# Top-2 gated mixture of three-layer experts with RMS-normalised gating

A Trainium2 kernel in Tile, and a series of changes to it. Each change is traced through the code, then its result is given.

The kernel routes 4096 tokens of width 256 to two of eight experts each and adds the weighted results into the output rows. `squares` fills `ss`, TensorE transposes and gate matmuls work in the eight PSUM banks `PB`, and one-hot matmuls turn slot ranks into row indices (`idxA` for the first `F` tiles, `idxR` for the others). Tiles of 128 rows are gathered by indirect DMA on the GpSimd queue and grouped into units of one to four tiles. For the large units, `Fast`, `Wide` and `Duo` compute the layers as seven block products, with block sums and differences from VectorE and copies and Relu on ScalarE. Tile derives the semaphores from the order in which the code accesses its buffers, and a few manual dependencies are added.

## The inputs

The reference program's inputs, by name, type and shape:

~~~text
x: float32 [64, 64, 256]
cond_256: float32 [64, 64]
L0_cond_rms_w: float32 [256]
L0_cond_wg_W: float32 [256, 8]
L0_cond_wg_b: float32 [8]
L0_cond_gg_W: float32 [64, 8]
L0_cond_gg_b: float32 [8]
L0_cond_W1: float32 [8, 256, 512]
L0_cond_b1: float32 [8, 512]
L0_cond_W2: float32 [8, 512, 512]
L0_cond_b2: float32 [8, 512]
L0_cond_W3: float32 [8, 512, 256]
L0_cond_b3: float32 [8, 256]
~~~

## The kernel

This version passes the check below. Parts that the changes do not touch are left out, as marked.

~~~python
from contextlib import ExitStack
import numpy as np
import concourse.bass as bass
import concourse.tile as tile
from concourse import mybir
from concourse.bass import ts
from concourse.masks import make_identity
from concourse._compat import with_exitstack
F32 = mybir.dt.float32
F16 = mybir.dt.float16
I32 = mybir.dt.int32
AF = mybir.ActivationFunctionType
ALU = mybir.AluOpType
AX = mybir.AxisListType
EPS = 1e-6
BIG = 3.0e38
CU = 4
SHAPES = [
    (5, 6, (125, 120, 117, 112, 96, 88, 77, 68)),
    (5, 5, (127, 124, 123, 116, 113, 108, 95, 86)),
    (6, 3, (128, 126, 121, 119, 116, 109, 96, 93)),
    (7, 4, (118, 96, 94, 91, 87, 79, 74, 70)),
# ... lines 23 to 63 left out
):
    nc = tc.nc
    V = nc.vector
    P = 128
    B, S, H = x.shape
    G = cond.shape[1]
    E, _, M = W1.shape
    NT = B * S
    NI = NT // P
    TPB = 4
    NG = NI // TPB
    HC = H // P
    MC = M // P
    REP = P // B
    TOPK = 2
    NA = 8
    GA = NA // TPB
    NB = NI - NA
    BT = 128
    SQ = 32
    NPAIR = NT * TOPK
    F = E - 1
    NREST = (NPAIR - max(0, TOPK - E + F) * BT + E * (BT - 1)) // BT
    NSURE = (NPAIR - F * BT) // BT
    NQ = (NSURE - 3 * E) // 4
    NP = (NSURE - E - 4 * NQ) // 2
    KN = 3
    NQT = min(q for q, _, _ in SHAPES)
    NS = len(SHAPES)
    RING, RING2 = 3, 4
    SLOTS = 4
    FULL, HALF, ONE = SLOTS * BT // CU, 2 * BT // CU, BT // CU
    M2, HB = M // 2, MC // 2
    GC = 16
    NCH = TOPK * NI // GC
# ... lines 99 to 104 left out
    const = ctx.enter_context(tc.tile_pool(name="const", bufs=1))
    wall = ctx.enter_context(tc.tile_pool(name="wall", bufs=1))
    psum = ctx.enter_context(tc.tile_pool(name="psum", bufs=1, space=bass.MemoryType.PSUM))
    PB = [psum.tile([P, 512], F32, tag=f"pb{k}", name=f"pb{k}") for k in range(8)]
    def buf(pool, shape, name, dt=F32):
        return pool.tile(shape, dt, tag=name, name=name)
    rings = {}
    def ring(pool, shape, tag, bufs, b, dt=F32):
        if tag not in rings:
            rings[tag] = [buf(pool, shape, f"{tag}_{k}", dt) for k in range(bufs)]
        return rings[tag][b % bufs]
    rwT = const.tile([P, HC], F32, name="rwT")
    wg_in = const.tile([P, HC, E], F32, name="wg_in")
    cond_sb = const.tile([B, G], F32, name="cond_sb")
    gg_sb = const.tile([G + 2, E], F32, name="gg_sb")
    vecs = const.tile([2 * E * MC, P], F32, name="vecs")
    b3_sb = const.tile([P, E, H], F32, name="b3_sb")
    w1r = [wall.tile([P, HC, M], F32, name=f"w1r{k}") for k in range(RING)]
    w2r = [wall.tile([P, MC, M], F32, name=f"w2r{k}") for k in range(RING2)]
    w3r = [wall.tile([P, MC, H], F32, name=f"w3r{k}") for k in range(RING)]
    big = wall.tile([P, NG - GA, TPB, H], F32, name="big")
    bigf = big.rearrange("p j k h -> p (j k h)")
    hid = [wall.tile([P, MC, SLOTS * BT], F32, name=f"hid{k}") for k in range(2)]
    ident = const.tile([P, P], F32, name="ident")
# ... lines 129 to 132 left out
    ones = const.tile([P, P], F32, name="ones")
    V.memset(ones, 1.0)
    ones16 = const.tile([P, P], F16, name="ones16")
    V.memset(ones16, 1.0)
    tri = const.tile([P, P], F16, name="tri")
# ... lines 138 to 140 left out
    ntri = const.tile([P, P], F16, name="ntri")
# ... lines 142 to 145 left out
    fresh = const.tile([P, NB, E], F32, name="fresh")
    V.memset(fresh, 0.0)
    V.memset(fresh[:, :, 0:1], -BIG)
    iotx = const.tile([P, P, GC], F16, name="iotx")
    nc.gpsimd.iota(iotx, [[1, P], [0, GC]], base=0, channel_multiplier=0, allow_small_or_imprecise_dtypes=True)
    iot = const.tile([P, 1], F32, name="iot")
    nc.gpsimd.iota(iot, [[0, 1]], base=0, channel_multiplier=1, allow_small_or_imprecise_dtypes=True)
    KE = KN * E
    eidx = const.tile([P, E], F32, name="eidx")
    nc.gpsimd.iota(eidx, [[1, E]], base=0, channel_multiplier=0, allow_small_or_imprecise_dtypes=True)
    firsts = const.tile([P, E], F32, name="firsts")
    nc.gpsimd.memset(firsts, float(BT))
    nc.gpsimd.memset(firsts[:, F:E], 0.0)
    shp = const.tile([P, NS, E + 2], F32, name="shp")
    known = [
        [*(E * w for w in ws), p + 9 * sum(w > 3 * FULL // 4 for w in ws) + 81 * q, NS - k]
        for k, (q, p, ws) in enumerate(SHAPES)
    ]
    each = np.ascontiguousarray(np.broadcast_to(np.array(known, np.float32), (P, NS, E + 2)))
    nc.gpsimd.dma_start(shp, nc.inline_tensor(each, name="shapes").ap())
    whole = const.tile([P, GC, NREST], F16, name="whole")
    OFFA = NT // 2 - 4
    assert OFFA % NI >= NA
    toka = const.tile([P, NA], F32, name="toka")
    nc.gpsimd.iota(toka, [[1, NA]], base=-OFFA, channel_multiplier=NI, allow_small_or_imprecise_dtypes=True)
    idxA = const.tile([P, E], I32, name="idxA")
    idxR = const.tile([P, NREST], I32, name="idxR")
    ebt = const.tile([P, 1], I32, name="ebt")
    nex = const.tile([P, 1], I32, name="nex")
    shut = const.tile([P, 1], F32, name="shut")
    vT = const.tile([P, 2, E, MC], F32, name="vT")
    xin = [big[:, j % (NG - GA)] for j in range(NG)]
    def load_x(j, n=1):
        k = j % (NG - GA)
        nc.sync.dma_start(
            big[:, k : k + n], xr[:, j * TPB : (j + n) * TPB, :].rearrange("p (j k) h -> p j k h", j=n)
        )
    gx = ctx.enter_context(tc.tile_pool(name="gx", bufs=1))
    def t2(name, n, dt=F32):
        return buf(gx, [P, n], name, dt)
    def t3(name, n):
        return buf(gx, [P, n, E], name)
    def te(name, dt=F32):
        return buf(gx, [P, E], name, dt)
    cw8B = t3("cw8B", NI)
    warm, ggate, epsb = te("warm"), te("ggate"), buf(gx, [P, 1], "epsb")
    wg_sb = buf(gx, [P, HC, 32], "wg_sb")
    condT = buf(gx, [G + 2, B, REP], "condT")
    ss = t2("ss", NI)
    graw = t3("graw", NI)
    gTf = buf(gx, [P, SLOTS * H], "gTs")
    gTs = gTf[:, 0 : TPB * P]
    ohA = buf(gx, [P, P, GC], "hotA", F16)
    sqs = {"A": buf(gx, [P, H], "sqA", F16), "V": buf(gx, [P, H], "sqV", F16)}
    TB = [PB[k] for k in (0, 1, 2, 5, 4)]
    def squares(i, eng):
        xi = xin[i // TPB][:, i % TPB, :]
        if eng == "A":
            nc.scalar.activation(sqs[eng], xi, AF.Square, accum_out=ss[:, i : i + 1])
        else:
            V.tensor_tensor_reduce(sqs[eng], xi, xi, 1.0, 0.0, ALU.mult, ALU.add, ss[:, i : i + 1])
    def turn(j, c, n, eng, bank):
        turn_pe(j, c, bank)
        turn_copy(n, eng, bank)
    def turn_pe(j, c, bank, ks=range(TPB)):
        for k in ks:
            nc.tensor.transpose(TB[bank][:, ts(k, P)], xin[j][:, k, ts(c, P)], ident)
    def turned(n):
        return hid[1 - n // 4][:, n % 4] if n < 8 else (qs[0] + mixA[2:])[n - 8]
    def turn_copy(n, eng, bank):
        tp, xTc = TB[bank], turned(n)
        if eng == "V":
            V.tensor_copy(xTc, tp)
        else:
            nc.scalar.copy(xTc, tp)
    def gates(c, bufs):
        for q, n in enumerate(bufs):
            nc.tensor.matmul(
                PB[3][32 * q : 32 * q + 32, :],
                lhsT=wg_sb[:, c, :],
                rhs=turned(n),
                start=c == 0,
                stop=c == HC - 1,
            )
    HT = TPB * P // 2
    def gates_2(bufs, bank, order):
        for q, c in order:
            for h in range(2):
                r = 32 * (2 * q + h)
                nc.tensor.matmul(
                    bank[r : r + 32, 0:HT],
                    lhsT=wg_sb[:, c, :],
                    rhs=turned(bufs[q][c])[:, ts(h, HT)],
                    start=c == 0,
                    stop=c == HC - 1,
                )
    def upright_2(dst):
        gtp = dst[:, 0:HT].rearrange("p (k r) -> p k r", k=2)
        for k in range(2):
            nc.tensor.transpose(gtp[:, k], gTs[:, ts(k, P)], ident)
        return gtp.rearrange("p k (q e) -> p q k e", q=4)[:, :, :, 0:E]
    def upright(bank):
        gtp = bank.rearrange("p (k r) -> p k r", k=TPB)
        for k in range(TPB):
            nc.tensor.transpose(gtp[:, k], gTs[:, ts(k, P)], ident)
        return gtp.rearrange("p k (q e) -> p q k e", q=TPB)[:, :, :, 0:E]
# ... lines 252 to 260 left out
    def busy(n):
        one = nc.const_aps.tensor(1.0, [P, P], F32)
        for _ in range(n):
            nc.tensor.matmul(PB[3][:, 0:P], lhsT=one, rhs=one, start=True, stop=True)
        nc.tensor.matmul(PB[3][:, 0 : P // 2], lhsT=one, rhs=one[:, 0 : P // 2], start=True, stop=True)
    class Part:
# ... lines 267 to 350 left out
        def totals(self):
            at = self.inc[:, 0 : 1 + E * self.n : self.n]
            nc.tensor.matmul(self.tot, lhsT=ones16, rhs=at, start=True, stop=True)
        def pick(self, dst):
            self.pick_all()
            self.pick_sum(dst)
        def pick_all(self):
            V.tensor_tensor(self.pre, self.slot.unsqueeze(1).to_broadcast([P, TOPK, E, self.n]), self.ohe, ALU.mult)
        def pick_sum(self, dst):
            with nc.allow_low_precision(reason="one term of the sum is not 0, and ranks are exact"):
                V.tensor_reduce(dst, self.pre.rearrange("p k e i -> p k i e"), AX.X, ALU.add)
# ... lines 362 to 364 left out
        def weights(self):
            den, d2 = self.t["den"], self.t["d2"]
            V.tensor_reduce(den, self.w, AX.X, ALU.add)
            V.reciprocal(den, den)
            V.tensor_tensor(d2, d2, den, ALU.mult)
        def first_of(self, eng):
            eng.tensor_tensor(
                self.cw8, self.ohe[:, 0].rearrange("p e i -> p i e"), self.over_e(self.t["den"]), ALU.mult
            )
        def spread(self, cwd, cw8, i0, eng=nc.gpsimd, queue=nc.gpsimd):
            eng.tensor_tensor(self.w, self.ohe[:, 1].rearrange("p e i -> p i e"), self.over_e(self.t["d2"]), ALU.mult)
            eng.tensor_tensor(self.cw8, self.cw8, self.w, ALU.add)
# ... lines 377 to 381 left out
    sa, sb = t2("sa", NREST), t2("sb", NREST)
    fills, loads, fetches, fetched = [], [], [], []
    def load_weights(e, parts=(0, 1, 2)):
        for k in parts:
            dst, src = (
                (w1r[e % RING], W1[e].rearrange("(p c) m -> p c m", c=HC)),
                (w2r[e % RING2], W2[e].rearrange("(c p) n -> p c n", p=P)),
                (w3r[e % RING], W3[e].rearrange("(c p) h -> p c h", p=P)),
            )[k]
            loads.append(nc.sync.dma_start(dst, src))
    squares_late = []
    left = [NA + i for i in (0, 1, 4, 5, 2, 3, 6, 7)] + list(range(NA + 8, NI))
    def some(n):
        for _ in range(n):
            squares(left.pop(0), "V")
    def first_part():
        rw2 = gTs[0:HC, 0:P]
        load_x(0)
        nc.scalar.dma_start(wg_in, wg_W.rearrange("(c p) e -> p c e", p=P))
        load_x(1)
        nc.scalar.dma_start(rw2, rms_w.rearrange("(c p) -> c p", c=HC))
        load_x(2)
        nc.scalar.dma_start(gg_sb[0:G, :], gg_W)
        for j in range(3, NG - GA):
            load_x(j)
        nc.scalar.sqrt(warm, ones[:, 0:E])
        V.memset(epsb, H * EPS)
        V.memset(wg_sb, 0.0)
        V.memset(condT[G : G + 2, :, :], 1.0)
        V.memset(cw8B, 0.0)
        for k in range(3):
            V.memset(ring(run, [P, H], "xg", 3, k), 0.0)
        V.memset(cgR, 0.0)
        busy(8)
        rwp, cps, gps = PB[7][:, P : P + HC], PB[7][0:G, 2 * P : 2 * P + B], PB[7][:, 3 * P : 3 * P + E]
        for i in (2, 3):
            squares(i, "A")
        for i in (0, 1):
            squares(i, "V")
        turn(0, 0, 0, "V", 0)
        turn(0, 1, 1, "A", 1)
        squares(TPB + 2, "A")
        nc.tensor.transpose(rwp, rw2, ident[:HC, :HC])
        V.tensor_copy(rwT, rwp)
        V.scalar_tensor_tensor(
            wg_sb[:, :, 0:E], wg_in, float(H) ** 0.5, rwT.unsqueeze(2).to_broadcast([P, HC, E]), ALU.mult, ALU.mult
        )
        squares(TPB, "V")
        turn(1, 0, 2, "V", 2)
        squares(TPB + 1, "V")
        turn(1, 1, 3, "A", 3)
        squares(TPB + 3, "A")
        for j in range(NG - GA, NG):
            load_x(j)
        nc.sync.dma_start(vecs[0 : E * MC, :], b1.rearrange("e (c p) -> (e c) p", p=P))
        nc.sync.dma_start(vecs[E * MC : 2 * E * MC, :], b2.rearrange("e (c p) -> (e c) p", p=P))
        load_weights(0, (0, 1))
        gates_2(((0, 1), (2, 3)), PB[3], ((0, 0), (0, 1), (1, 0), (1, 1)))
        nc.tensor.transpose(cps, cond_sb, ident[:B, :B])
        pA.norm(True)
        nc.gpsimd.dma_start(cwdA.rearrange("(p i) e -> p i e", p=P)[:, NA:NI, :], cw8B[:, NA:NI, :])
        nc.scalar.copy(gTs[:, 0:HT], PB[3][:, 0:HT])
        nc.scalar.copy(condT[0:G], cps.unsqueeze(2).to_broadcast([G, B, REP]))
        turn_pe(GA, 0, 0)
# ... lines 446 to 466 left out
        )
        turn_copy(6, "A", 1)
        turn(GA + 3, 1, 7, "A", 2)
        gates(0, range(4))
        j0 = GA + 4
        pA.exps()
        for _ in range(2):
            squares(left.pop(0), "A")
        V.scalar_tensor_tensor(
            pA.slot, pA.inc[:, 1:].rearrange("p (e i) -> p e i", e=E), -1.0, pA.along(pA.adj), ALU.add, ALU.add
        )
        pA.pick(lo16A.rearrange("p (k i) -> p k i", k=TOPK))
        tabA = PB[7][:, 0:E]
        GH = GC // 4
        for g0 in range(0, GC, GH):
            hs = slice(g0, g0 + GH)
            V.tensor_tensor(
                ohA[:, :, hs], iotx[:, :, hs], lo16A[:, hs].unsqueeze(1).to_broadcast([P, P, GH]), ALU.is_equal
            )
            for g in range(g0, g0 + GH):
                nc.tensor.matmul(tabA, lhsT=ohA[:, :, g], rhs=mvA[:, g, :], start=(g == 0), stop=(g == GC - 1))
            if g0 + GH < GC:
                turn_pe(j0, 0, 3, [g0 // GH])
        pA.totals()
        turn_pe(j0, 0, 3, [TPB - 1])
        turn_copy(8, "A", 3)
        V.tensor_scalar(sa[:, 0:E], tabA, 0.0, float(NT), ALU.is_equal, ALU.mult)
        V.scalar_tensor_tensor(idxA, tabA, float(OFFA), sa[:, 0:E], ALU.add, ALU.add)
        V.tensor_copy(totA1, pA.tot)
        some(3)
    def other_loads():
        sent = nc.gpsimd.memset(shut, 0.0)
        load_weights(1, (0,))
        tc.add_manual_dep(
            loads[2].ins,
            sent.ins.name,
            mybir.DependencyInfo(mybir.DependencyClass.Sync, mybir.DependencyReason.DATA),
            reason="the first tile's rows are asked for first",
        )
        load_weights(0, (2,))
        load_weights(1, (1,))
        load_weights(2, (0,))
        nc.sync.dma_start(b3_sb[:, 0:2], b3[0:2].unsqueeze(0).to_broadcast([P, 2, H]))
        load_weights(1, (2,))
        load_weights(2, (1,))
    def second_part():
        j0 = GA + 4
        vps = PB[6][:, 384 : 384 + 2 * E * MC]
        gates(1, range(4, 8))
        nc.scalar.copy(gTs, PB[3])
        turn_pe(j0, 1, 0)
        turn_pe(j0 + 1, 0, 4)
        turn_copy(9, "A", 0)
        turn_copy(10, "V", 4)
        pA.weights()
        raw = upright(PB[2])
        nc.scalar.copy(graw[:, NA : NA + 4 * TPB, :].rearrange("p (q k) e -> p q k e", q=4), raw)
        turn_pe(j0 + 1, 1, 1)
        turn_copy(11, "A", 1)
        nc.tensor.transpose(vps, vecs, ident[: 2 * E * MC, : 2 * E * MC])
        V.tensor_copy(vT.rearrange("p l e c -> p (l e c)"), vps)
        gates_2(((8, 9), (10, 11)), PB[7], ((0, 0), (1, 0)))
        squares(left.pop(), "A")
        squares(left.pop(), "A")
        transpose_x(0)
        squares(left.pop(), "A")
        gates_2(((8, 9), (10, 11)), PB[7], ((0, 1), (1, 1)))
        squares_late.extend((left.pop(), left.pop()))
        some(6)
    def third_part():
        nc.scalar.copy(gTs[:, 0:HT], PB[7][:, 0:HT])
        some(len(left))
    def last_upright():
        nc.scalar.copy(
            graw[:, NA + 4 * TPB : NI, :].rearrange("p (q k) e -> p q k e", q=4), upright_2(PB[6])
        )
        V.memset(pB.same[:, :, 0:1], 0.0)
        pB.norm(False)
    mms, placed, spread_high = [], [], []
    def table(n=TOPK * NI):
        while mms and mms[0][2] < n:
            lo, hi, g = mms.pop(0)
            nc.tensor.matmul(PB[7][:, 0:NREST], lhsT=lo, rhs=hi, start=(g == 0), stop=(g == TOPK * NI - 1))
    def rest():
        more, mm, base, offs, nbf = (te(a) for a in ("more", "mm", "base", "offs", "nbf"))
        nb_i, ints, fl = te("nb_i", I32), buf(gx, [P, 4, E], "ints", I32), t3("fl", 4)
        names = ("zero", "pair", "last", "q16", "key", "keys", "code_e", "odds", "quads", "baseA")
        zero, pair, last, q16, key, keys, code_e, odds, quads, baseA = (te(a) for a in names)
# ... lines 555 to 563 left out
        place, turn_e = t2("place", 1), t2("turn_e", 1)
        placed.append(place)
        flat = pin.rearrange("p a k e -> p a (k e)")
        parts, into, owner = (flat[:, k] for k in range(3))
# ... lines 568 to 667 left out
        LW, HW = P * GC // 2, NREST * GC // 2
# ... lines 669 to 723 left out
    run = ctx.enter_context(tc.tile_pool(name="run", bufs=1))
    ww, cgs = {}, {}
    adds = []
    def shapes():
# ... lines 728 to 731 left out
        for q, p, ws in SHAPES:
            arm = [(4 * i, FULL) for i in range(q)]
            b = 4 * q + 2 * p
            for w in ws:
                arm.append((b, w))
                b += (w + ONE - 1) // ONE
            yield arm + [(4 * q + 2 * i, HALF) for i in range(p)]
    ARMS = list(shapes())
    plan = ARMS[0][0:NQT]
    def width(u):
        return BT if u < F else CU * plan[u - F][1]
    def size(u):
        return (width(u) + BT - 1) // BT
    def paired(u):
        return size(u) > 1
    def tiles(u):
        b = u if u < F else F + plan[u - F][0]
        return list(range(b, b + size(u)))
    def turn_of(u, k):
        return (u if u < F else F + sum(size(v) for v in range(F, u))) + k
    def within(u, k):
        return slice(k * BT, min(k * BT + BT, width(u)))
    def slots(u):
        n = size(u)
        s0 = 0 if n > 2 else u * n % SLOTS
        return slice(s0, s0 + n)
    def index(b):
        return idxA[:, b : b + 1] if b < F else idxR[:, b - F : b - F + 1]
    def fetch(dst, src, b):
        return nc.gpsimd.indirect_dma_start(
            out=dst,
            out_offset=None,
            in_=src,
            in_offset=bass.IndirectOffsetOnAxis(ap=index(b), axis=0),
            bounds_check=NT - 1,
            oob_is_err=False,
        )
    xgE = buf(run, [P, max(SLOTS * H, NI * NREST // 2)], "xgE")
    tokw = xgE[:, 0 : NI * NREST // 2].bitcast(F16).rearrange("p (i t) -> p i t", i=NI)
    xgR = [
        xgE[:, 0 : SLOTS * H].rearrange("p (s h) -> p s h", h=H),
        bigf[:, NG * TPB * H - GA * TPB * H - SLOTS * H :].rearrange("p (s h) -> p s h", h=H),
    ]
    def gather(b):
        fetches.append(fetch(ring(run, [P, H], "xg", 3, b), xrows, b))
    def gather_unit(u):
        for k, b in enumerate(tiles(u)):
            fetches.append(fetch(xgR[(u - F) % 2][:, k], xrows, b))
    NCG = 16
    cgR = buf(run, [P, NCG, E], "cg")
    def gather_cw(u):
        for k, b in enumerate(tiles(u)):
            cg = cgs[b] = cgR[:, turn_of(u, k) % NCG]
            fetch(cg, (cwdA if b < F else cwdR)[:, :], b)
    xT = buf(run, [P, HC, SLOTS, BT], "xT")
    shs = gTf.rearrange("p (s k f) -> p s k f", s=SLOTS, k=P // SQ)
    scr = [tc.dram_tile([SLOTS * P // SQ, P, HC * SQ], F32, name=f"scr{k}") for k in range(3)]
    def passing(u):
        return scr[u % 3][0 : len(tiles(u)) * P // SQ]
    def stow(u):
        nc.sync.dma_start(
            passing(u).rearrange("q r f -> r q f"),
            xgR[(u - F) % 2][:, 0 : size(u)].rearrange("r s (g f) -> r (s g) f", g=P // SQ),
        )
    def shuffle(u):
# ... lines 797 to 800 left out
    def transpose_x(u):
        bs, w, s0 = tiles(u), len(tiles(u)), slots(u).start
        if u > F:
            for k in range(w):
                V.transpose(
                    xT[:, :, s0 + k, :].rearrange("p c (b k) -> p k c b", b=SQ),
                    shs[:, s0 + k].rearrange("p k (a c) -> p k c a", a=SQ),
                )
            return
        for c in range(HC):
            g = ring(run, [P, H], "xg", 3, u)
            nc.tensor.transpose(PB[4][:, ts(c, BT)], g.rearrange("p (r c) -> p c r", c=HC)[:, c], ident)
        nc.scalar.copy(xT[:, :, s0, :], PB[4][:, 0 : HC * BT].rearrange("p (c t) -> p c t", c=HC))
# ... lines 814 to 838 left out
    UEA = [[PB[0], PB[1], PB[2]], [PB[4], PB[7], PB[3]]]
# ... lines 840 to 853 left out
    QUEUES = {mybir.EngineType.SP: nc.sync, mybir.EngineType.Activation: nc.scalar}
# ... lines 855 to 860 left out
    def stream_3(u, engine=mybir.EngineType.Activation):
        e = expert(u, engine)
        QUEUES[engine].dma_start(w3r[u % RING], W3[e].rearrange("e (c p) h -> p (e c) h", p=P))
    def streams(u, end):
        for _ in one_by_one(u, end):
            pass
# ... lines 867 to 883 left out
    def scales(u):
        for k, b in enumerate(tiles(u)):
            cw = ring(run, [P, 1], "cw", 8, turn_of(u, k))
            nc.scalar.copy(cw, cgs[b][:, expert(u, mybir.EngineType.Activation)])
            cgs[b] = cw
    def scaled(u, eng="V"):
        cws = []
        if u >= F:
# ... lines 892 to 904 left out
        ww[u].append(cws)
    def scaled_onto(u, k, old):
        b = tiles(u)[k]
        cw = cgs.pop(b)
        bc = ring(run, [P, H], "bc", 4, turn_of(u, k))
        b3e = b3_sb[:, expert(u, mybir.EngineType.DVE)].rearrange("p e h -> p (e h)")
        if old is None:
            V.tensor_scalar(bc, b3e, cw, None, ALU.mult)
        else:
            V.scalar_tensor_tensor(bc, b3e, cw, old, ALU.mult, ALU.add)
        ww[u][4][k] = (cw, bc)
# ... lines 916 to 939 left out
    class Fast:
# ... lines 941 to 948 left out
        def tall(self, t):
            return t.rearrange("p (c t) -> p c t", c=HB)
        def src(self, i, j):
            c = slice(i * self.k, (i + 1) * self.k)
            if self.l:
                return hid[0][:, c, j * self.w : (j + 1) * self.w]
            i0 = slots(self.u).start * BT + j * self.w
            return xT[:, c].rearrange("p c s t -> p c (s t)")[:, :, i0 : i0 + self.w]
        def dst(self, i, j):
            return hid[self.l][:, i * HB : (i + 1) * HB, j * self.w : (j + 1) * self.w]
        def blocks(self):
# ... lines 960 to 964 left out
            return [w1[:, 0:n, 0:M2], w1[:, n:HC, 0:M2], w1[:, n:HC, M2:M]] + s1
        def fold(self):
            a11, a12, a22, s1_, s2_, s3_, s4_ = self.blocks()
            if self.l:
                a21 = ww[self.u][2][:, 0:HB, M2:M]
            else:
                a21 = ww[self.u][0][:, 0 : HC // 2, M2:M]
            V.tensor_tensor(s1_, a21, a22, ALU.add)
            yield
            V.tensor_tensor(s2_, s1_, a11, ALU.subtract)
            yield
            V.tensor_tensor(s3_, a11, a21, ALU.subtract)
            yield
            V.tensor_tensor(s4_, a12, s2_, ALU.subtract)
            yield
# ... lines 980 to 989 left out
        def mix(self, k):
            t, b = self.t, self.src
            d, x, y = ((0, b(0, 1), b(0, 0)), (1, b(1, 1), t[0]), (2, b(1, 1), b(0, 1)), (3, b(1, 0), t[1]))[k - 1]
            V.tensor_tensor(t[d], x, y, ALU.subtract)
        def p(self, k):
            a11, a12, a22, s1_, s2_, s3_, s4_ = self.blocks()
            t, b = self.t, self.src
            bank, w, x, new = {
                1: (self.U, a11, b(0, 0), True),
                2: (self.A, a12, b(1, 0), not self.seeded),
                3: (self.X, s4_, b(1, 1), False),
                4: (self.U, a22, t[3], False),
                5: (self.X, s1_, t[0], True),
                6: (self.U, s2_, t[1], False),
                7: (self.U, s3_, t[2], False),
            }[k]
            for n in range(HB):
                for c in range(self.k):
                    nc.tensor.matmul(
                        bank[:, ts(n, self.w)],
                        lhsT=w[:, c, ts(n, P)],
                        rhs=x[:, c],
                        start=new and n == 0 and c == 0,
                        stop=n == HB - 1 and c == self.k - 1,
                        skip_group_check=True,
                    )
            if k == 1 and self.seeded:
                nc.scalar.copy(self.A, self.U)
            elif k in (1, 5, 6):
                nc.scalar.copy(self.q[(1, 6, 5).index(k)], self.tall(self.X if k == 5 else self.U))
        def c11(self):
            if self.seeded:
                for n in range(HB):
                    self.relu(n, self.dst(0, 0)[:, n], self.tall(self.A)[:, n])
                return
            x = self.dst(0, 0)
            V.tensor_tensor(x, self.tall(self.A), self.q[0], ALU.add)
            if self.l:
                self.r11()
        def r11(self):
            x = self.dst(0, 0)
            for n in range(HB):
                self.relu(n, x[:, n], x[:, n])
        def c12(self):
            V.tensor_tensor(self.dst(0, 1), self.tall(self.X), self.q[1], ALU.add)
        def c22(self):
            V.tensor_tensor(self.dst(1, 1), self.tall(self.U), self.q[2], ALU.add)
# ... lines 1037 to 1051 left out
        def r2(self):
            for n in range(HB):
                x = self.dst(1, 0)[:, n]
                self.relu(HB + n, x, x)
        def relu(self, n, out, src):
            nc.scalar.activation(out, src, AF.Relu, bias=ww[self.u][1][:, self.l, n : n + 1])
        def r1(self):
            for n in range(HB):
                x = hid[self.l][:, n, self.w : 2 * self.w]
                self.relu(n, x, x)
        def r22(self):
            for n in range(HB):
                x = self.dst(1, 1)[:, n]
                self.relu(HB + n, x, x)
        def r21(self):
            for n in range(HB):
                self.relu(HB + n, self.dst(1, 0)[:, n], self.tall(self.U)[:, n])
# ... lines 1069 to 1076 left out
    class Wide:
        def __init__(self, u):
# ... lines 1079 to 1087 left out
            self.q = [t[:, 0:H] for t in qs[1]]
        def fold(self):
            (b11, b12), (b21, b22), t = *self.b, self.t
            for d, x, y in ((t[0], b12, b11), (t[2], b22, b12), (t[1], b22, t[0]), (t[3], b21, t[1])):
                V.tensor_tensor(d, x, y, ALU.subtract)
                yield
        def mix(self, k):
            (a11, a21), (a12, a22), s = *self.a, self.s
            x, y, op = {
                1: (a21, a22, ALU.add),
                2: (s[0], a11, ALU.subtract),
                3: (a11, a21, ALU.subtract),
                4: (a12, s[1], ALU.subtract),
            }[k]
            V.tensor_tensor(s[k - 1], x, y, op)
        def p(self, k):
            (a11, a21), (a12, a22), s = *self.a, self.s
            (b11, b12), (b21, b22), t = *self.b, self.t
            bank, a, b, new = {
                1: (self.U, a11, b11, True),
                2: (self.A, a12, b21, False),
                3: (self.X, s[3], b22, False),
                4: (self.U, a22, t[3], False),
                5: (self.X, s[0], t[0], True),
                6: (self.U, s[1], t[1], False),
                7: (self.U, s[2], t[2], False),
            }[k]
            for j in range(2):
                for c in range(HB):
                    nc.tensor.matmul(
                        bank[:, ts(j, H // 2)],
                        lhsT=a[:, c, ts(j, P)],
                        rhs=b[:, c],
                        start=new and j == 0 and c == 0,
                        stop=j == 1 and c == HB - 1,
                        skip_group_check=True,
                    )
            if k == 1:
                nc.scalar.copy(self.A, self.U)
            elif k in (5, 6):
                nc.scalar.copy(self.q[(6, 5).index(k)], self.X if k == 5 else self.U)
# ... lines 1129 to 1137 left out
    class Duo(Wide):
# ... lines 1139 to 1149 left out
        def seed(self):
            nc.scalar.copy(self.U, self.b3[:, 0 : H // 2])
            nc.scalar.copy(self.X, self.b3d)
        def seed_third(self):
            nc.scalar.copy(self.last, self.b3)
        def p(self, k):
            (a11, a21), (a12, a22), s = *self.a, self.s
            (b11, b12), (b21, b22), t = *self.b, self.t
            bank, a, b = {
                1: (self.U, a11, b11),
                2: (self.A, a12, b21),
                3: (self.X, s[3], b22),
                4: (self.U, a22, t[3]),
                5: (self.X, s[0], t[0]),
                6: (self.U, s[1], t[1]),
                7: (self.U, s[2], t[2]),
            }[k]
            for c in range(HB):
                nc.tensor.matmul(
                    bank, lhsT=a[:, c], rhs=b[:, c], start=False, stop=c == HB - 1, skip_group_check=True
                )
            if k == 1:
                nc.scalar.copy(self.A, self.U)
            elif k == 6:
                nc.scalar.mul(self.q[0], self.U, self.cw[0])
            elif k == 5:
                nc.scalar.mul(self.q[1], self.X, self.cw[1])
        def c(self, j, i):
# ... lines 1178 to 1181 left out
            else:
                V.scalar_tensor_tensor(y, bank, self.cw[j], self.q[q], ALU.mult, ALU.add)
        def third(self):
            w3 = ww[self.u][3]
            for c in range(MC):
# ... lines 1187 to 1209 left out
        def send(self, k):
            send(self.u, tiles(self.u)[k], y_of(self.u, k), rows(self.u, k), False)
    def duo(u):
        return paired(u) and 2 <= size(u - 1) < SLOTS
    def sums(u, k):
        bank, part = {1: (u % 2, 0), 4: (k // 2, k % 2)}.get(size(u), (k % 2, k // 2))
        return PB[5 + bank][:, ts(part, H)]
    def layer3(u, which=None, order=range(MC)):
        w3 = ww[u][3]
        for k in which or range(size(u)):
            for i, n in enumerate(order):
                nc.tensor.matmul(
                    sums(u, k), lhsT=hid[1][:, n, ts(k, BT)], rhs=w3[:, n, :], start=(i == 0), stop=(i == MC - 1)
                )
# ... lines 1224 to 1232 left out
    def give(u, which=None, summed=False, written=False, held=None):
        bs, cws = tiles(u), ww[u][4]
        given.setdefault(u, 0)
        for k in which or range(size(u)):
            b = bs[k]
            cw, bc = cws[k]
            n = within(u, k).stop - k * BT
            y = y_of(u, k)
            src = y if summed else sums(u, k)
            V.scalar_tensor_tensor(y[0:n], src[0:n], cw[0:n], bc[0:n], ALU.mult, ALU.add)
            if held is None:
                send(u, b, y, n, written)
            else:
                held.append((u, b, y, n, written))
            given[u] += 1
        if given[u] == len(bs):
            ww.pop(u)
    def send(u, b, y, n, written):
# ... lines 1251 to 1273 left out
        for a in behind:
            tc.add_manual_dep(
# ... lines 1276 to 1285 left out
    NF = 4
    def hold(a):
        tc.add_manual_dep(
# ... lines 1289 to 1361 left out
    def fill(k, queue=nc.scalar):
        i = NA + k * (NB // NF)
        f = queue.dma_start(our[:, i : i + NB // NF, :], xr[:, i : i + NB // NF, :])
        for a in sum(adds, []):
            tc.declare_no_dep(f.ins, a.ins, reason="the first F tiles hold tokens of the first part alone")
        fills.append(f)
    def fetches_of(u, last):
        far = F + 1 < u + 2 < last
        if far:
            gather_unit(u + 2)
            stow(u + 2)
        return far
    def last_tile(u, old):
        w3, y, cw = ww[u][3], y_of(u, 0), cgs.pop(tiles(u)[0])
        b3e = b3_sb[:, expert(u, mybir.EngineType.Activation)].rearrange("p e h -> p (e h)")
        banks = [PB[k][:, 0 : H // 2] for k in (5, 3)]
        hs = [ts(j, H // 2) for j in range(2)]
        for bank, h in zip(banks, hs):
            nc.scalar.copy(bank, b3e[:, h])
        for bank, h in zip(banks, hs):
            for n in range(MC):
                nc.tensor.matmul(
                    bank,
                    lhsT=hid[1][:, n, 0:BT],
                    rhs=w3[:, n, h],
                    start=False,
                    stop=n == MC - 1,
                    skip_group_check=True,
                )
            V.scalar_tensor_tensor(y[:, h], bank, cw, old[:, h], ALU.mult, ALU.add)
        send(u, tiles(u)[0], y, rows(u, 0), True)
        ww.pop(u)
    def step(u, last):
        far = fetches_of(u, last)
        if u == last:
            old = xgR[(u - F) % 2][:, 0]
            for a in adds[-1][:-1]:
                hold(a)
            reads.append(fetch(old, orows, tiles(u - 1)[0]))
        if u < last:
            layer1(u)
            if u >= F:
                streams(u, last)
        if u + 1 < last:
            gather_cw(u + 1)
        while held:
            send(*held.pop(0))
        if u - 1 >= F:
            scales(u - 1)
        if u < last:
# ... lines 1412 to 1417 left out
        if u == F - 1:
            stow(F + 1)
            shuffle(F + 1)
            stream_2(F + 1, mybir.EngineType.SP)
            for _ in Fast(F, 0).fold():
                pass
            folds = first_folds.append(Fast(F, 1).fold()) or iter(())
            for _ in range(2):
                next(first_folds[0])
        if far:
            shuffle(u + 2)
        if u == last:
            ww[u - 1].append({})
            for k in reversed(range(size(u - 1))):
                if k == 0 and size(u - 1) == 2:
                    last_tile(u - 1, old)
                    break
                scaled_onto(u - 1, k, None if k else old)
                layer3(u - 1, [k], (2, 3, 0, 1) if 2 * k * BT >= width(u - 1) else range(MC))
                give(u - 1, [k], written=k == 0)
            reads.clear()
            return
        layer3(u - 1)
        if u == F - 1:
            stream_1(F + 2, mybir.EngineType.SP)
            stream_3(F + 1, mybir.EngineType.SP)
        give(u - 1, held=held if u == F - 1 else None)
        for _ in folds:
            pass
    def step_fast(u, last):
        if u == F:
# ... lines 1449 to 1462 left out
            f.mix(2)
            f.c11()
        far = fetches_of(u, last)
        while held:
            send(*held.pop(0))
        follows = u + 1 < last
        if follows:
            gather_cw(u + 1)
        f, g = Fast(u, 0), Fast(u, 1)
        staged = g.fold()
        fast_next = follows and paired(u + 1)
        nf = Fast(u + 1, 0) if fast_next else None
        n = size(u - 1)
        if u == F:
            layer3_of(u - 1, range(HB, MC))
            f.p(5)
            f.mix(3)
            f.mix(4)
            for _ in first_folds.pop():
                pass
            f.p(6)
            f.p(3)
            f.r11()
            f.c12()
            f.r1()
            f.p(7)
            f.c22()
            f.r22()
            g.mix(1)
            f.p4_apart(PB[3])
            fill(1)
            f.c21()
            g.p(1)
            f.r2()
            g.mix(2)
            give(u - 1)
            g.mix(3)
            b3_differences(slice(F - 1, E))
            stage_1(u + 1)
            g.mix(4)
            for _ in nf.fold():
                pass
        elif size(u - 1) == SLOTS:
            before, third = Fast(u - 1, 1), Wide(u - 1)
            scales(u - 1)
            f.p(1)
            if u == F + 1:
                fill(2)
            before.c22()
            before.r22()
            for k in (1, 2, 3):
                g.sum_of(k)
            before.p(3)
            f.p(5)
            before.c12()
            before.r1()
            g.sum_of(4)
            for _ in third.fold():
                pass
            before.p(4)
            before.r21()
            for k in (1, 2, 3):
                third.mix(k)
            f.p(2)
            f.c11()
            f.p(6)
            third.mix(4)
            if u == F + 1:
                fill(3)
            f.p(3)
            f.c12()
            third.p(1)
            if u > F + 1:
                f.r1()
            third.p(5)
            if u > F + 1:
                g.mix(1)
            third.p(6)
            if u == F + 1:
                f.r1()
            scaled(u - 1, "A")
            third.p(2)
            third.c(0, 0)
            if u == F + 1:
                g.mix(1)
            f.p(7)
            f.c22()
            f.r22()
            if u != CUT - 1:
                streams(u, last)
            third.p(7)
            third.c(1, 1)
            third.p(3)
            third.c(0, 1)
            give(u - 1, (0, 1), True)
            if follows:
                stage_1(u + 1)
            g.mix(2)
            f.p(4)
            f.r21()
            g.mix(3)
            third.p(4)
            third.c(1, 0)
            if fast_next:
                for _ in nf.fold():
                    pass
            give(u - 1, (2, 3), True)
            g.mix(4)
        else:
            before = Fast(u - 1, 1)
            scales(u - 1)
            pair = Duo(u - 1)
            folded = pair.fold()
            f.p(1)
            before.c22()
            pair.seed()
            before.r22()
            while len(rest_of) > 1:
                rest_of.pop(0)()
            before.p(3)
            f.p(5)
            before.c12()
            before.r1()
            for _ in folded:
                pass
            before.p(4)
            before.r21()
            pair.mix(1)
            pair.mix(3)
            pair.mix(2)
            f.p(2)
            f.p(6)
            pair.p(1)
            f.c11()
            if size(u - 1) > 2:
                pair.seed_third()
            f.p(3)
            pair.mix(4)
            f.c12()
            next(staged)
            while rest_of:
                rest_of.pop(0)()
            pair.p(5)
            pair.p(6)
            f.r1()
            pair.p(2)
            scaled_first = pair.c(0, 0)
            f.p(7)
            f.c22()
            f.r22()
            pair.p(7)
            pair.c(1, 1)
            g.mix(1)
            pair.p(3)
            pair.c(0, 1)
            if not follows:
                hold(scaled_first)
            pair.send(0)
            next(staged)
            g.mix(2)
            if follows:
                stage_1(u + 1)
            next(staged)
            g.mix(3)
            if size(u - 1) > 2:
                pair.third()
            f.p(4)
            f.r21()
            next(staged)
            pair.p(4)
            pair.c(1, 0)
# ... lines 1634 to 1680 left out
    CUT = F + NQT - 2
    ENGS = (
# ... lines 1683 to 1688 left out
    EARLY = (mybir.EngineType.DVE, mybir.EngineType.Activation)
# ... lines 1690 to 1729 left out
_INS = [
# ... lines 1731 to 1733 left out
_OUTS = [((64, 64, 256), "float32")]
def kernel(**inputs):
# ... lines 1736 to 1742 left out
    for name in _INS:
        a = _np.ascontiguousarray(inputs[name])
        arrays[f"in_{name}_dram"] = a
        args.append(nc.dram_tensor(f"in_{name}_dram", a.shape, _mybir.dt.from_np(a.dtype), kind="ExternalInput").ap())
    for i, (shape, dtype) in enumerate(_OUTS):
        dt = _mybir.dt.from_np(_np.dtype(dtype))
        args.append(nc.dram_tensor(f"out_{i}_dram", shape, dt, kind="ExternalOutput").ap())
# ... lines 1750 to 1755 left out
~~~

## The check

Each version is built for the chip and then run in the instruction-level simulator with its race detector on. The run must end, and the outputs must be finite and agree with the reference within bounds. A version can fail by a data race (a PSUM bank conflict among them), a semaphore race, a deadlock, NaN or inf, wrong values, a read of memory that it has not written, or a refusal by the build. The simulator fills memory that was never written with NaN and refuses most reads of bytes that still belong to an earlier tile. Tile gives a tile its slot at its first write; tiles of one tag take their slots in the order in which the code first writes them, while other ready work may be reordered; a deadlock over slots is found when the kernel is built.

## Change 1, to the kernel above

~~~diff
--- before.py
+++ after.py
@@ -169,6 +169,7 @@
     toka = const.tile([P, NA], F32, name="toka")
     nc.gpsimd.iota(toka, [[1, NA]], base=-OFFA, channel_multiplier=NI, allow_small_or_imprecise_dtypes=True)
     idxA = const.tile([P, E], I32, name="idxA")
+    rowA = const.tile([P, E], I32, name="rowA")
     idxR = const.tile([P, NREST], I32, name="idxR")
     ebt = const.tile([P, 1], I32, name="ebt")
     nex = const.tile([P, 1], I32, name="nex")
@@ -409,8 +410,6 @@
         V.memset(wg_sb, 0.0)
         V.memset(condT[G : G + 2, :, :], 1.0)
         V.memset(cw8B, 0.0)
-        for k in range(3):
-            V.memset(ring(run, [P, H], "xg", 3, k), 0.0)
         V.memset(cgR, 0.0)
         busy(8)
         rwp, cps, gps = PB[7][:, P : P + HC], PB[7][0:G, 2 * P : 2 * P + B], PB[7][:, 3 * P : 3 * P + E]
@@ -490,10 +489,11 @@
         pA.totals()
         turn_pe(j0, 0, 3, [TPB - 1])
         turn_copy(8, "A", 3)
+        V.tensor_scalar(rowA, tabA, float(OFFA), None, ALU.add)
         V.tensor_scalar(sa[:, 0:E], tabA, 0.0, float(NT), ALU.is_equal, ALU.mult)
         V.scalar_tensor_tensor(idxA, tabA, float(OFFA), sa[:, 0:E], ALU.add, ALU.add)
         V.tensor_copy(totA1, pA.tot)
-        some(3)
+        some(1)
     def other_loads():
         sent = nc.gpsimd.memset(shut, 0.0)
         load_weights(1, (0,))
@@ -512,27 +512,29 @@
     def second_part():
         j0 = GA + 4
         vps = PB[6][:, 384 : 384 + 2 * E * MC]
-        gates(1, range(4, 8))
-        nc.scalar.copy(gTs, PB[3])
         turn_pe(j0, 1, 0)
         turn_pe(j0 + 1, 0, 4)
         turn_copy(9, "A", 0)
         turn_copy(10, "V", 4)
+        turn_pe(j0 + 1, 1, 1)
+        turn_copy(11, "A", 1)
+        gates(1, range(4, 8))
+        gates_2(((8, 9), (10, 11)), PB[7], ((0, 0), (1, 0), (0, 1), (1, 1)))
+        nc.scalar.copy(gTs, PB[3])
+        some(1)
         pA.weights()
+        nc.tensor.transpose(vps, vecs, ident[: 2 * E * MC, : 2 * E * MC])
+        V.tensor_copy(vT.rearrange("p l e c -> p (l e c)"), vps)
+        squares(left.pop(), "A")
+        g = ring(run, [P, H], "xg", 3, 0).rearrange("p (r c) -> p c r", c=HC)
+        for c, (bank, eng) in enumerate(((PB[4], nc.scalar.copy), (PB[5], V.tensor_copy))):
+            nc.tensor.transpose(bank[:, 0:BT], g[:, c], ident)
+            eng(xT[:, c, 0, :], bank[:, 0:BT])
         raw = upright(PB[2])
         nc.scalar.copy(graw[:, NA : NA + 4 * TPB, :].rearrange("p (q k) e -> p q k e", q=4), raw)
-        turn_pe(j0 + 1, 1, 1)
-        turn_copy(11, "A", 1)
-        nc.tensor.transpose(vps, vecs, ident[: 2 * E * MC, : 2 * E * MC])
-        V.tensor_copy(vT.rearrange("p l e c -> p (l e c)"), vps)
-        gates_2(((8, 9), (10, 11)), PB[7], ((0, 0), (1, 0)))
         squares(left.pop(), "A")
-        squares(left.pop(), "A")
-        transpose_x(0)
-        squares(left.pop(), "A")
-        gates_2(((8, 9), (10, 11)), PB[7], ((0, 1), (1, 1)))
         squares_late.extend((left.pop(), left.pop()))
-        some(6)
+        some(7)
     def third_part():
         nc.scalar.copy(gTs[:, 0:HT], PB[7][:, 0:HT])
         some(len(left))
@@ -757,12 +759,12 @@
         return slice(s0, s0 + n)
     def index(b):
         return idxA[:, b : b + 1] if b < F else idxR[:, b - F : b - F + 1]
-    def fetch(dst, src, b):
+    def fetch(dst, src, b, at=None):
         return nc.gpsimd.indirect_dma_start(
             out=dst,
             out_offset=None,
             in_=src,
-            in_offset=bass.IndirectOffsetOnAxis(ap=index(b), axis=0),
+            in_offset=bass.IndirectOffsetOnAxis(ap=index(b) if at is None else at, axis=0),
             bounds_check=NT - 1,
             oob_is_err=False,
         )
@@ -773,7 +775,7 @@
         bigf[:, NG * TPB * H - GA * TPB * H - SLOTS * H :].rearrange("p (s h) -> p s h", h=H),
     ]
     def gather(b):
-        fetches.append(fetch(ring(run, [P, H], "xg", 3, b), xrows, b))
+        fetches.append(fetch(ring(run, [P, H], "xg", 3, b), xrows, b, rowA[:, b : b + 1]))
     def gather_unit(u):
         for k, b in enumerate(tiles(u)):
             fetches.append(fetch(xgR[(u - F) % 2][:, k], xrows, b))
~~~

The change replaces the zeroing of the `xg` buffers by gathers through an unmasked index `rowA`, reorders `second_part`, and redistributes the `squares` calls. Two things are to be checked: whether `rowA` names a valid row of `xrows` for every slot, empty ones included, and whether the new order in `second_part` reads each of `PB[3]`, `PB[4]`, `PB[5]` and `PB[7]` before its contents are replaced.

`rowA` is `tabA` plus `OFFA`. `idxA` is the same sum plus `sa`, which is `NT` only where `tabA` is 0. With `NT` = 4096, `OFFA` is 2044, and `assert OFFA % NI >= NA` (28 against 8) keeps 0 from meaning a first-part token. A filled slot therefore has `rowA` equal to `idxA`. An empty slot has 2044, inside `bounds_check=NT - 1`, so each `gather(b)` writes all 128 rows. `gather_cw` still uses `index(b)`, where an empty slot is 6140 and is skipped, so its weight stays at the zero from `V.memset(cgR, 0.0)`.

`tabA` in `PB[7]` is read in `first_part`, before `gates_2` writes there. Each `(q, h)` of `gates_2` has its own quadrant, and the Trainium skill's PSUM page says a first matmul clears bits only in quadrants it writes. The turns ahead of `gates(1, range(4, 8))` use `PB[0]`, `PB[4]` and `PB[1]`, so `PB[3]` keeps its `c` = 0 sums until `gTs` is copied. `turn_copy(10, "V", 4)` and `turn_copy(8, "A", 3)` read `PB[4]` and `PB[5]` before the `xg` transposes replace them, and Tile orders each write behind those reads.

Verdict: it passes the check.

Result: the version passed the check.

## Change 2, to the kernel above

~~~diff
--- before.py
+++ after.py
@@ -1395,8 +1395,6 @@
         far = fetches_of(u, last)
         if u == last:
             old = xgR[(u - F) % 2][:, 0]
-            for a in adds[-1][:-1]:
-                hold(a)
             reads.append(fetch(old, orows, tiles(u - 1)[0]))
         if u < last:
             layer1(u)
@@ -1429,9 +1427,6 @@
         if u == last:
             ww[u - 1].append({})
             for k in reversed(range(size(u - 1))):
-                if k == 0 and size(u - 1) == 2:
-                    last_tile(u - 1, old)
-                    break
                 scaled_onto(u - 1, k, None if k else old)
                 layer3(u - 1, [k], (2, 3, 0, 1) if 2 * k * BT >= width(u - 1) else range(MC))
                 give(u - 1, [k], written=k == 0)
@@ -1482,7 +1477,6 @@
                 pass
             f.p(6)
             f.p(3)
-            f.r11()
             f.c12()
             f.r1()
             f.p(7)
@@ -1506,6 +1500,8 @@
             before, third = Fast(u - 1, 1), Wide(u - 1)
             scales(u - 1)
             f.p(1)
+            if u == CUT - 1:
+                streams(u, last)
             if u == F + 1:
                 fill(2)
             before.c22()
~~~

The change removes the `hold` calls and the `last_tile` branch from the last step, removes `f.r11()` from unit `F`, and adds a `streams` call at `CUT - 1`. Two things are to be checked: whether `old` is fetched from `orows` only after the earlier adds to those rows have landed, and whether unit `F`'s `dst(0, 0)` has had bias and Relu applied before layer 2 reads it.

`hold(a)` calls `tc.add_manual_dep`, which records an edge and changes no operand. Without the `last_tile` branch, tile 0 takes `scaled_onto(u - 1, 0, old)`, which makes `bc` equal to `b3e` times `cw` plus `old`, and `give` adds the bank times `cw`. `last_tile` put `b3e` in the bank and formed bank times `cw` plus `old`, which is the same sum. The second place decides.

In the `u == F` branch `f` is `Fast(u, 0)`, so `self.l` is 0. A seeded `c11` applies `relu` itself. An unseeded one stores `self.A` plus `self.q[0]` and calls `r11` only under `if self.l:`. The kernel calls `f.r11()` after `f.c11()`, which on a seeded block would add the bias twice, so unit `F` is unseeded and that call alone finishes `dst(0, 0)`.

The remaining `f.r1()`, `f.r22()` and `f.r2()` treat `dst(0, 1)`, `dst(1, 1)` and `dst(1, 0)`. `g.mix(1)` and `g.p(1)` then read block (0, 0) of `hid[0]` with no bias and with its negative values kept. Layers 2 and 3 carry this into the outputs of half of unit `F`'s 512 slots.

Verdict: it gives wrong values.

Result: the version gave wrong values.

~~~text
output 0 (64, 64, 256): relative error 3.201e-02 (under 2e-2 is asked for); farthest at (28, 35, 242): 2.310152053833008 for 1.2738001346588135
~~~

## Change 3, on top of change 1

~~~diff
--- before.py
+++ after.py
@@ -521,7 +521,7 @@
         gates(1, range(4, 8))
         gates_2(((8, 9), (10, 11)), PB[7], ((0, 0), (1, 0), (0, 1), (1, 1)))
         nc.scalar.copy(gTs, PB[3])
-        some(1)
+        some(2)
         pA.weights()
         nc.tensor.transpose(vps, vecs, ident[: 2 * E * MC, : 2 * E * MC])
         V.tensor_copy(vT.rearrange("p l e c -> p (l e c)"), vps)
@@ -1570,40 +1570,31 @@
                     pass
             give(u - 1, (2, 3), True)
             g.mix(4)
-        else:
+        elif duo(u):
             before = Fast(u - 1, 1)
             scales(u - 1)
             pair = Duo(u - 1)
-            folded = pair.fold()
             f.p(1)
             before.c22()
             pair.seed()
             before.r22()
-            while len(rest_of) > 1:
-                rest_of.pop(0)()
             before.p(3)
             f.p(5)
             before.c12()
             before.r1()
-            for _ in folded:
-                pass
+            pair.fold()
             before.p(4)
             before.r21()
             pair.mix(1)
+            pair.mix(2)
             pair.mix(3)
-            pair.mix(2)
             f.p(2)
+            f.c11()
             f.p(6)
+            pair.mix(4)
             pair.p(1)
-            f.c11()
-            if size(u - 1) > 2:
-                pair.seed_third()
             f.p(3)
-            pair.mix(4)
             f.c12()
-            next(staged)
-            while rest_of:
-                rest_of.pop(0)()
             pair.p(5)
             pair.p(6)
             f.r1()
~~~

The change guards the two-pass branch with `duo(u)`, calls `pair.fold()` without a loop, reorders the mixes, and drops `pair.seed_third()`, the `rest_of` loops and one `next(staged)`. Two things are to be checked: whether every step of `staged` and every entry of `rest_of` runs before its result is needed, and whether `pair.t` holds this unit's weight differences when `pair.p` reads it.

`staged` is `g.fold()`, and `Fast.fold` yields after `s1_`, `s2_`, `s3_` and `s4_`. The printed part of the branch had four `next(staged)` calls, and the three left carry it to `s3_`, one step behind. Both `rest_of.pop(0)()` loops are gone, so an entry waiting when the branch begins is not called in its printed lines. `pair.seed_third()`, whose `nc.scalar.copy(self.last, self.b3)` lays `b3` under a third tile, is gone as well.

`Duo` derives from `Wide`, whose `fold` holds `yield`. The version it starts from ran it with `for _ in folded:`; the bare `pair.fold()` builds a generator and drops it, so none of the four subtractions into `t` is issued for this unit.

`Duo.p` still multiplies by `t[0]` for `k` = 5, `t[1]` for 6, `t[2]` for 7 and `t[3]` for 4. These operands are whatever the storage held before, not the differences of this unit's weights. In the first shape, widths 96, 88, 77 and 68 give three-tile units (384 down to 272 slots), followed by six two-tile units, so the branch runs repeatedly and a large share of the outputs is wrong.

Verdict: it gives wrong values.

Result: the version gave wrong values.

~~~text
output 0 (64, 64, 256): relative error 4.237e-01 (under 2e-2 is asked for); farthest at (45, 63, 154): -6.565303802490234 for 1.6451458930969238
~~~
